# Two attention layers, each followed by a routed and shared expert feed-forward

A Trainium2 kernel in Tile, and a series of changes to it. Each change is traced through the code, then its result is given.

After the setup, a single Python loop issues the instructions in program order: each iteration emits at most one step of score maxima and one of exponentials, then takes pieces from the deques `queue`, `vector`, `moves`, `fill` and `routed_fill`, each paced by a budget. TensorE writes scores, projections and expert products into four two-bank PSUM pairs; VectorE and ScalarE evacuate them, and GpSimd does masks, scatters and gathers. Tokens are sorted by expert: `scatter` writes normalized rows into a DRAM buffer, `routed` works through its 128-row tiles with gathered expert weights, and `collect` with `combine` adds the results back into `xs`. Tile orders accesses by semaphores derived from the tiles, with queue order alone between two TensorE matmuls or transposes, and `declare_no_dep` removes an edge. Slots of each tag go to tiles in the order of their first writes, so the deques' order decides whether slots come free.

## The inputs

The reference program's inputs, by name, type and shape:

~~~text
L0_attn_a_x: float32 [2, 1024, 256]
L0_attn_a_w_qkv: float32 [256, 288]
L0_attn_a_b_qkv: float32 [288]
L0_attn_a_w_fc: float32 [256, 256]
L0_attn_a_b_fc: float32 [256]
L0_attn_b_Wq: float32 [256, 256]
L0_attn_b_Wk: float32 [256, 256]
L0_attn_b_Wv: float32 [256, 256]
L0_attn_b_Wo: float32 [256, 256]
L0_ffn_w12: float32 [8, 256, 256]
L0_ffn_w3: float32 [8, 256, 128]
L0_ffn_router_w: float32 [8, 256]
L0_ffn_expert_bias: float32 [8]
L0_ffn_sw1: float32 [1024, 256]
L0_ffn_sw2: float32 [1024, 256]
L0_ffn_sw3: float32 [256, 1024]
~~~

## The kernel

This version passes the check below.

~~~python
from collections import deque
from contextlib import ExitStack
from functools import partial
import numpy as np
import concourse.bass as bass
import concourse.tile as tile
from concourse import mybir
from concourse.masks import make_identity
from concourse._compat import with_exitstack
F32 = mybir.dt.float32
I32 = mybir.dt.int32
AF = mybir.ActivationFunctionType
ALU = mybir.AluOpType
AX = mybir.AxisListType
P = 128
BATCH, SEQ, E = 2, 1024, 256
H, D = 16, 16
NG = 4
TB = 512
NTB = BATCH * SEQ // TB
NX, HS, HR = 8, 1024, 128
NS = HS // 128
SORTED = [(1, (0,)), (1, (1,)), (1, (2,)), (1, (3,)), (3, (0, 1)), (3, (2,)), (3, (3,))]
TILES = [2 * len(tbs) * TB // 128 + NX - 1 for _, tbs in SORTED]
EC = E // P
NEG = -1e30
R_SHIFT, R_LO, R_HI = 16, 17, 18
ENGINES = {
    mybir.EngineType.PE,
    mybir.EngineType.DVE,
    mybir.EngineType.Activation,
    mybir.EngineType.Pool,
    mybir.EngineType.SP,
}
SLOPES = [0.5 ** (h * 8.0 / H) for h in range(1, H + 1)]
@with_exitstack
def tile_block(ctx: ExitStack, tc: tile.TileContext, a: dict, out: bass.AP):
    nc = tc.nc
    const = ctx.enter_context(tc.tile_pool(name="const", bufs=1))
    lnp = ctx.enter_context(tc.tile_pool(name="ln", bufs=3))
    ap = ctx.enter_context(tc.tile_pool(name="attn", bufs=2))
    dp = ctx.enter_context(tc.tile_pool(name="attn_dr", bufs=2, space=bass.MemoryType.DRAM))
    fp = ctx.enter_context(tc.tile_pool(name="ffn", bufs=2))
    pool = ctx.enter_context(tc.tile_pool(name="psum", bufs=1, space=bass.MemoryType.PSUM))
    xs = []
    for tb in range(NTB):
        t = const.tile([P, TB // P, E], F32, tag=f"x{tb}", name=f"x{tb}")
        nc.sync.dma_start(t, a["x"][tb * TB : (tb + 1) * TB, :].rearrange("(t p) d -> p t d", p=P))
        xs.append(t)
    def load(name, shape, src, eng):
        t = const.tile(shape, F32, tag=name, name=name)
        eng.dma_start(t, src)
        return t
    def rows(ap):
        return ap.rearrange("(c p) n -> p c n", p=P)
    def attention_weights(s, eng):
        w = {}
        for n in ("wk", "wv"):
            src = a[f"{s}_{n}"]
            w[n] = load(f"{s}_{n}", [P, src.shape[0] // P, src.shape[1]], rows(src), eng)
        w["bias"] = load(f"{s}_bias", list(a[f"{s}_bias"].shape), a[f"{s}_bias"], eng)
        return w
    def load_over(w, n, eng):
        src = a[f"{'ab'[w]}_{n}"]
        t = const.tile([P, src.shape[0] // P, src.shape[1]], F32, tag=n, name=f"{'ab'[w]}_{n}")
        eng.dma_start(t, rows(src))
        ws[w][n] = t
    ws = [attention_weights("a", nc.scalar), None]
    load_over(0, "wq", nc.scalar)
    load_over(0, "wo", nc.scalar)
    bv = load("a_bv", [P, D], a["a_bv"].partition_broadcast(P), nc.scalar)
    bo = load("a_bo", [P, E], a["a_bo"].partition_broadcast(P), nc.scalar)
    nc.vector.tensor_scalar(ws[0]["bias"][:, 0:NG], ws[0]["bias"][:, 0:NG], D**-0.5, None, ALU.mult)
    w_r = load("router", [P, EC, NX], rows(a["router"]), nc.gpsimd)
    e_bias = load("ebias", [P, NX], a["ebias"].partition_broadcast(P), nc.gpsimd)
    w_3 = load("w3", [P, NS, E], a["w3"], nc.gpsimd)
    ws[1] = attention_weights("b", nc.gpsimd)
    ident = const.tile([P, P], F32, tag="ident", name="ident")
    make_identity(nc, ident)
    hidden_keys = const.tile([P, TB], F32, tag="hidden", name="hidden")
    nc.gpsimd.memset(hidden_keys, 0.0)
    nc.gpsimd.affine_select(
        out=hidden_keys[:, TB - P : TB],
        in_=hidden_keys[:, TB - P : TB],
        compare_op=ALU.is_ge,
        fill=NEG,
        base=0,
        pattern=[[-1, P]],
        channel_multiplier=1,
    )
    later_keys = const.tile([P, P], F32, tag="later", name="later")
    nc.gpsimd.memset(later_keys, 0.0)
    nc.gpsimd.affine_select(
        out=later_keys,
        in_=later_keys,
        compare_op=ALU.is_ge,
        fill=NEG,
        base=0,
        pattern=[[1, P]],
        channel_multiplier=-1,
    )
    lower = const.tile([P, NX, NX], F32, tag="lower", name="lower")
    nc.gpsimd.memset(lower, 1.0)
    nc.gpsimd.affine_select(
        out=lower, in_=lower, compare_op=ALU.is_gt, fill=0.0, base=0, pattern=[[1, NX], [-1, NX]], channel_multiplier=0
    )
    before = const.tile([P, P], F32, tag="before", name="before")
    nc.gpsimd.memset(before, 1.0)
    nc.gpsimd.affine_select(
        out=before, in_=before, compare_op=ALU.is_gt, fill=0.0, base=0, pattern=[[1, P]], channel_multiplier=-1
    )
    ones = const.tile([P, P], F32, tag="ones", name="ones")
    nc.gpsimd.memset(ones, 1.0)
    NT = max(TILES)
    tile_at = const.tile([P, NT], F32, tag="tile_at", name="tile_at")
    nc.gpsimd.iota(tile_at, pattern=[[1, NT]], base=0, channel_multiplier=0, allow_small_or_imprecise_dtypes=True)
    row_at = const.tile([P, 1], F32, tag="row_at", name="row_at")
    nc.gpsimd.iota(row_at, pattern=[[0, 1]], base=0, channel_multiplier=1, allow_small_or_imprecise_dtypes=True)
    sorted_x = [dp.tile([NT * P, E], F32, tag=f"sx{i}", name=f"sx{i}", bufs=1) for i in range(2)]
    sorted_y = [dp.tile([NT * P, E], F32, tag=f"sy{i}", name=f"sy{i}", bufs=1) for i in range(2)]
    zeros = hidden_keys[:, 0:E]
    for t in sorted_x:
        nc.gpsimd.dma_start(t.rearrange("(j p) d -> p j d", p=P), zeros.unsqueeze(1).broadcast_to([P, NT, E]))
    nc.gpsimd.tensor_scalar(w_3, w_3, 0.5, None, ALU.mult)
    ps = [pool.tile([P, 2, 512], F32, tag=f"ps{i}", name=f"ps{i}") for i in range(4)]
    pairs, halves = deque(range(4)), []
    def one():
        if not halves:
            n, _ = two()
            halves.extend([(n, 0), (n, 1)])
        n, j = halves.pop(0)
        return (n, j), ps[n][:, j, :]
    def free_one(at):
        halves.insert(0, at)
        n = at[0]
        if (n, 0) in halves and (n, 1) in halves:
            halves.remove((n, 0))
            halves.remove((n, 1))
            pairs.append(n)
    turns_of = [0] * 4
    def two():
        n = pairs.popleft()
        turns_of[n] += 1
        return n, ps[n]
    def alone(at, ins):
        n, j = at
        own = ins.ins.engine
        key = f"bank{n}_{turns_of[n]}_"
        tc.add_to_no_dep_group(f"{key}{j}_{own}", ins.ins)
        for e in (mybir.EngineType.PE, mybir.EngineType.DVE, mybir.EngineType.Activation):
            if e != own:
                tc.declare_no_dep(ins.ins, group=f"{key}{1 - j}_{e}", reason="another bank of the pair")
    vector = deque()
    queue = deque()
    fill, routed_fill = deque(), deque()
    moves = deque()
    later = []
    def after(steps, f):
        later.append([steps, f])
    def chain(*steps):
        def add(i):
            if i < len(steps):
                q, f, *us = steps[i]
                f = partial(run, i, f)
                if us:
                    q.append((us[0], f))
                elif i:
                    after(0, partial(q.append, f))
                else:
                    q.append(f)
        def run(i, f):
            f()
            add(i + 1)
        add(0)
    def layernorm_pieces(s, tb, xh):
        x = xs[tb]
        nt = TB // P
        st = lnp.tile([P, nt, 6], F32, tag="st", name=f"st{s}_{tb}")
        mv = lnp.tile([P, nt, 2], F32, tag="mv", name=f"mv{s}_{tb}")
        rstd = lnp.tile([P, nt], F32, tag="rstd", name=f"rstd{s}_{tb}")
        def stats(t):
            nc.vector.bn_stats(st[:, t, :], x[:, t, :])
            nc.vector.bn_aggr(mv[:, t, :], st[:, t, :])
        ve = lnp.tile([P, nt], F32, tag="ve", name=f"ve{s}_{tb}")
        tmp = lnp.tile([P, nt], F32, tag="tmp", name=f"tmp{s}_{tb}")
        def guess():
            nc.vector.tensor_scalar(ve, mv[:, :, 1], 1e-5, None, ALU.add)
            nc.vector.tensor_scalar(rstd.bitcast(I32), ve.bitcast(I32), 1, None, ALU.arith_shift_right)
            nc.vector.tensor_scalar(
                rstd.bitcast(I32), rstd.bitcast(I32), -1.0, float(0x5F3759DF), ALU.mult, ALU.add
            )
        def newton():
            nc.vector.scalar_tensor_tensor(tmp, ve, -0.5, rstd, ALU.mult, ALU.mult)
            nc.vector.tensor_tensor(tmp, tmp, rstd, ALU.mult)
            nc.vector.scalar_tensor_tensor(rstd, tmp, 1.5, rstd, ALU.add, ALU.mult)
        def apply(t):
            h = lnp.tile([P, E], F32, tag=f"xh{s % 2}", name=f"xh{s}_{tb}_{t}", bufs=8 if s % 2 else 4)
            nc.vector.tensor_scalar(
                h, x[:, t, :], mv[:, t, 0:1], rstd[:, t : t + 1], ALU.subtract, ALU.mult
            )
            xh.append(h)
        r = [(0.55, partial(stats, t)) for t in range(nt)] + [(0.5, guess)] + [(0.5, newton)] * 3
        return r + [(0.25, partial(apply, t)) for t in range(nt)]
    xts, xhs, turning = {}, {}, []
    def turn(s, tb, c, xh):
        if c == 0:
            xts[s, tb] = lnp.tile([P, EC, TB], F32, tag=f"xt{s % 2}", name=f"xt{s}_{tb}", bufs=1 + s % 2)
        xt = xts[s, tb]
        n, pt = one()
        for t in range(TB // P):
            alone(n, nc.tensor.transpose(pt[:, t * P : (t + 1) * P], xh[t][:, c * P : (c + 1) * P], ident))
        if c == 0:
            alone(n, nc.vector.tensor_copy(xt[:, c, :], pt))
        else:
            alone(n, nc.scalar.copy(xt[:, c, :], pt))
        free_one(n)
    def normalize(s, tb, then):
        xh = xhs[s, tb] = []
        def turns():
            todo = [partial(turn, s, tb, c, xh) for c in range(EC)] + [then]
            if s % 2:
                after(0, partial(queue.extend, todo))
            else:
                turning.append(((s // 2, tb, 0), todo))
        vector.extend(layernorm_pieces(s, tb, xh) + [(0.0, turns)])
    LAG = 10
    units = [(w, tb, g4) for w in range(2) for tb in range(NTB) for g4 in range(NG)]
    qs, ks, vs, maxima = {}, {}, {}, {}
    def multi_query(w):
        return w == 0
    def key_tile(w, tb, g4):
        return ks[w, tb, 0 if multi_query(w) else g4]
    def queries(w, tb, g4):
        n, pq = one()
        for c in range(EC):
            alone(n, nc.tensor.matmul(
                pq,
                ws[w]["wq"][:, c, g4 * P : (g4 + 1) * P],
                xts[2 * w, tb][:, c, :],
                start=(c == 0),
                stop=(c == EC - 1),
            ))
        at = g4 if multi_query(w) else g4 * 2 + tb % 2
        q = ap.tile([P, TB], F32, tag="q", name=f"q{w}{tb}{g4}", bufs=5)
        qs[w, tb, g4] = q
        alone(n, nc.scalar.activation(q, pq, AF.Identity, bias=ws[w]["bias"][:, at : at + 1], scale=D**-0.5))
        free_one(n)
    def keys(w, tb, g4):
        n, pk = one()
        for c in range(EC):
            alone(n, nc.tensor.matmul(
                pk,
                ws[w]["wk"][:, c, g4 * P : (g4 + 1) * P],
                xts[2 * w, tb][:, c, :],
                start=(c == 0),
                stop=(c == EC - 1),
            ))
        k = ap.tile([P, TB], F32, tag="k", name=f"k{w}{tb}{g4}", bufs=8)
        ks[w, tb, g4] = k
        nb = ws[w]["bias"].shape[1]
        alone(n, nc.scalar.activation(k, pk, AF.Identity, bias=ws[w]["bias"][:, nb - 1 : nb]))
        free_one(n)
        if not multi_query(w):
            cols = slice(tb % 2 * TB, (tb % 2 + 1) * TB)
            for j, r in enumerate((R_LO, R_HI)):
                nc.gpsimd.dma_start(k[r:P:32, :], a["ramp"][j, cols].partition_broadcast(4))
    def values(w, tb, k0, vb, nh):
        nk = TB // P
        if k0 == 0:
            v = ap.tile([P, nk, nh, D + 1], F32, tag=f"v{w}", name=f"v{w}{tb}", bufs=3)
            nc.gpsimd.memset(v[:, :, :, D : D + 1], 1.0)
            vs[w, tb] = v
        v = vs[w, tb]
        n, pv = one()
        pv = pv[:, 0 : vb * nh * D].rearrange("p (k h d) -> p k h d", k=vb, d=D)
        for i in range(vb):
            kt = k0 + i
            for c in range(EC):
                alone(n, nc.tensor.matmul(
                    pv[:, i, :, :],
                    xts[2 * w, tb][:, c, kt * P : (kt + 1) * P],
                    ws[w]["wv"][:, c, :],
                    start=(c == 0),
                    stop=(c == EC - 1),
                ))
        if multi_query(w):
            alone(n, nc.vector.tensor_tensor(
                v[:, :, 0, 0:D], pv[:, :, 0, :], bv.unsqueeze(1).broadcast_to([P, nk, D]), ALU.add
            ))
        else:
            alone(n, nc.vector.tensor_copy(v[:, k0 : k0 + vb, :, 0:D], pv))
        free_one(n)
    def pieces(w, tb, g4):
        r = [partial(queries, w, tb, g4)]
        if not multi_query(w) or g4 == 0:
            r.append(partial(keys, w, tb, g4))
        if g4 == 0:
            nh = 1 if multi_query(w) else H
            vb = min(TB // P, TB // (nh * D))
            r += [partial(values, w, tb, k0, vb, nh) for k0 in range(0, TB // P, vb)]
        return r
    def heads(pr, lhs, l0, rhs, c0, c1):
        ns, pair = two()
        for j in range(2):
            r = slice((2 * pr + j) * 32, (2 * pr + j + 1) * 32)
            nc.tensor.matmul(pair[:, j, c0:c1], lhs[r, l0 : l0 + P], rhs[r, c0:c1], start=True, stop=True)
        return ns, pair
    def max_scores(n, t, ck, pr):
        w, tb, g4 = units[n]
        if t == ck == pr == 0:
            maxima[n] = (
                ap.tile([P, NG, TB // P], F32, tag="nm", name=f"nm{n}", bufs=3),
                ap.tile([P, NG, TB // P], F32, tag="mx", name=f"mx{n}", bufs=3),
            )
        wd = (t + 1) * P if ck == tb % 2 else TB
        return heads(pr, qs[w, tb, g4], t * P, key_tile(w, tb - tb % 2 + ck, g4), 0, wd)
    def max_read(n, t, ck, pr, ns, pair):
        w, tb, g4 = units[n]
        nm, mx = maxima[n]
        if ck == tb % 2:
            wd = (t + 1) * P
            for j in range(2):
                h = 2 * pr + j
                junk = ap.tile([P, TB], F32, tag="junk", name=f"junk{n}_{t}_{h}", bufs=1)
                nc.vector.tensor_tensor_reduce(
                    junk[:, 0:wd],
                    pair[:, j, 0:wd],
                    hidden_keys[:, TB - wd : TB],
                    -1.0,
                    -NEG,
                    ALU.add,
                    ALU.min,
                    nm[:, h, t : t + 1],
                )
        else:
            nc.vector.tensor_reduce(mx[:, 2 * pr : 2 * pr + 2, t], pair, AX.X, ALU.max, negate=True)
        pairs.append(ns)
    def max_join(n):
        nm, mx = maxima[n]
        if units[n][1] % 2 == 1:
            nc.vector.tensor_tensor(nm, nm, mx, ALU.min)
    def max_turn(n):
        w, tb, g4 = units[n]
        nm, _ = maxima.pop(n)
        bank, pm = one()
        pm = pm[0 : NG * 4, 0:P]
        alone(bank, nc.tensor.transpose(pm, nm.rearrange("p h t -> p (h t)"), ident))
        row = ap.tile([NG * 4, P], F32, tag="row", name=f"row{n}", bufs=1)
        alone(bank, nc.scalar.copy(row, pm))
        free_one(bank)
        nc.sync.dma_start(qs[w, tb, g4][R_SHIFT:P:32, :].rearrange("p (t i) -> p t i", i=P), row)
    def first_query(n, kb):
        return max(0, kb - 4 * (units[n][1] % 2)) * P
    def exp_scores(n, kb, pr):
        w, tb, g4 = units[n]
        k = key_tile(w, tb - tb % 2 + kb // 4, g4)
        return heads(pr, k, kb % 4 * P, qs[w, tb, g4], first_query(n, kb), TB)
    def exp_read(n, kb, pr, ns, pair, e):
        w, tb, g4 = units[n]
        c0 = first_query(n, kb)
        diagonal = kb >= 4 * (tb % 2)
        for j in range(2):
            if diagonal and not multi_query(w) and SLOPES[g4 * 4 + 2 * pr + j] * P > 80:
                blk = pair[:, j, c0 : c0 + P]
                nc.vector.tensor_tensor(blk, blk, later_keys, ALU.add)
        nc.scalar.activation(e[:, 2 * pr : 2 * pr + 2, c0:TB], pair[:, :, c0:TB], AF.Exp)
        pairs.append(ns)
        if diagonal:
            blk = e[:, 2 * pr : 2 * pr + 2, c0 : c0 + P]
            nc.gpsimd.affine_select(
                out=blk,
                in_=blk,
                compare_op=ALU.is_ge,
                fill=0.0,
                base=0,
                pattern=[[0, 2], [1, P]],
                channel_multiplier=-1,
            )
    parts = {}
    def weigh(n, k0, es):
        w, tb, g4 = units[n]
        v = vs[w, tb - tb % 2 + k0 // 4]
        bank, av = one()
        for i, e in enumerate(es):
            c0 = first_query(n, k0 + i)
            for g in range(4):
                alone(bank, nc.tensor.matmul(
                    av[g * 32 : g * 32 + D + 1, c0:TB],
                    v[:, i, 0 if multi_query(w) else g4 * 4 + g, :],
                    e[:, g, c0:TB],
                    start=(i == 0),
                    stop=(i == 3),
                ))
        if k0 == 0:
            u = ap.tile([P, TB], F32, tag="u", name=f"u{n}", bufs=2)
            alone(bank, nc.scalar.copy(u, av))
            parts[n] = u
        else:
            u = parts[n]
            alone(bank, nc.vector.tensor_tensor(u, u, av, ALU.add))
        free_one(bank)
        if k0 == 4 * (tb % 2):
            gather(n, parts.pop(n))
    outs, done = {}, {}
    def gather(n, u):
        w, tb, g4 = units[n]
        if g4 % 2 == 0:
            outs[w, tb] = (
                ap.tile([P, TB], F32, tag="uc", name=f"uc{n}", bufs=3),
                ap.tile([P, TB], F32, tag="rb", name=f"rb{n}", bufs=2),
            )
        uc, rb = outs[w, tb]
        den = ap.tile([P, 16], F32, tag="den", name=f"den{n}", bufs=2)
        p0 = (g4 % 2) * 64
        for g in range(4):
            nc.sync.dma_start(den[g * 32 : (g + 1) * 32, :], u[g * 32 + D : g * 32 + D + 1, :])
        for g in range(4):
            nc.sync.dma_start(uc[p0 + g * D : p0 + (g + 1) * D, :], u[g * 32 : g * 32 + D, :])
        after(2, partial(divide, n, den, uc, rb))
    def divide(n, den, uc, rb):
        w, tb, g4 = units[n]
        nc.vector.reciprocal(den, den)
        row = dp.tile([4, TB], F32, tag="dr", name=f"dr{n}", bufs=2)
        nc.sync.dma_start(row.rearrange("g (p c) -> (g p) c", c=16), den)
        p0 = (g4 % 2) * 64
        for g in range(4):
            nc.sync.dma_start(rb[p0 + g * D : p0 + (g + 1) * D, :], row[g, :].partition_broadcast(D))
        if g4 % 2 == 1:
            after(2, partial(multiply, n, uc, rb))
    def multiply(n, uc, rb):
        w, tb, g4 = units[n]
        nc.gpsimd.tensor_tensor(uc, uc, rb, ALU.mult)
        done.setdefault((w, tb), []).append(uc)
        if g4 == NG - 1:
            for t in range(0, TB // P, 2):
                queue.append(partial(project, w, tb, t))
            queue.append(partial(start_ffn, w, tb))
            if (w, tb) == (0, NTB - 1):
                queue.append(partial(load_over, 1, "wo", nc.sync))
    def project(w, tb, t0):
        n, po = one()
        po = po.rearrange("p (k d) -> p k d", k=2)
        for k in range(2):
            for g in range(2):
                alone(n, nc.tensor.matmul(
                    po[:, k, :],
                    done[w, tb][g][:, (t0 + k) * P : (t0 + k + 1) * P],
                    ws[w]["wo"][:, g, :],
                    start=(g == 0),
                    stop=(g == 1),
                ))
        x = xs[tb][:, t0 : t0 + 2, :]
        alone(n, nc.vector.tensor_tensor(x, x, po, ALU.add))
        free_one(n)
    picks, placed, scattered, collected = {}, {}, set(), set()
    def sorting(ln, tb):
        return next(f for f, (l, tbs) in enumerate(SORTED) if l == ln and tb in tbs)
    def token_tile(f, t):
        return SORTED[f][1][t * P // TB], t % (TB // P)
    def routing(ln, tb, then):
        xt = xts[ln, tb]
        nt = TB // P
        n = f"{ln}_{tb}"
        f = sorting(ln, tb)
        tbs = SORTED[f][1]
        t0 = tbs.index(tb) * nt
        if t0 == 0:
            picks[f] = (
                fp.tile([P, 2, len(tbs) * nt, NX], F32, tag="picked", name=f"picked{f}", bufs=1),
                fp.tile([P, len(tbs) * nt, NX], F32, tag="cw", name=f"cw{f}", bufs=1),
            )
        m0, m1 = (picks[f][0][:, k, t0 : t0 + nt, :] for k in range(2))
        cw = picks[f][1][:, t0 : t0 + nt, :]
        def small(x, shape):
            return fp.tile(shape, F32, tag=x, name=f"{x}{n}", bufs=1)
        sg, sel, rank, top = (small(x, [P, nt, NX]) for x in ("sg", "sel", "rank", "top"))
        tot = small("tot", [P, nt])
        full = [P, nt, NX, NX]
        gt, eq = small("gt", full), small("eq", full)
        other = sel.unsqueeze(2).broadcast_to(full)
        own = sel.unsqueeze(3).broadcast_to(full)
        def scores():
            bank, pr = one()
            pr = pr[:, 0 : nt * NX].rearrange("p (t e) -> p t e", e=NX)
            for t in range(nt):
                for c in range(EC):
                    mm = nc.tensor.matmul(
                        pr[:, t, :], xt[:, c, t * P : (t + 1) * P], w_r[:, c, :], start=(c == 0), stop=(c == EC - 1)
                    )
                    alone(bank, mm)
            alone(bank, nc.scalar.activation(sg, pr, AF.Tanh, scale=0.5))
            free_one(bank)
        def selection():
            nc.vector.tensor_scalar(sg, sg, 0.5, 0.5, ALU.mult, ALU.add)
            nc.vector.tensor_tensor(sel, sg, e_bias.unsqueeze(1).broadcast_to([P, nt, NX]), ALU.add)
        def better():
            nc.vector.tensor_tensor(gt, other, own, ALU.is_gt)
        def equal():
            nc.vector.tensor_tensor(eq, other, own, ALU.is_equal)
        def equal_before():
            nc.vector.tensor_tensor(eq, eq, lower.unsqueeze(1).broadcast_to(full), ALU.mult)
        def ranks():
            nc.vector.tensor_tensor(gt, gt, eq, ALU.add)
            nc.vector.tensor_reduce(rank, gt, AX.X, ALU.add)
        def best():
            nc.vector.tensor_scalar(m0, rank, 0.5, None, ALU.is_lt)
            nc.vector.tensor_scalar(m1, rank, 1.0, None, ALU.is_equal)
            nc.vector.scalar_tensor_tensor(top, rank, 1.5, sg, ALU.is_lt, ALU.mult)
        def shares():
            nc.vector.tensor_reduce(tot, top, AX.X, ALU.add)
            nc.vector.tensor_scalar(tot, tot, 1e-9, None, ALU.add)
            nc.vector.reciprocal(tot, tot)
            nc.vector.scalar_tensor_tensor(
                cw, top, 0.5, tot.unsqueeze(2).broadcast_to([P, nt, NX]), ALU.mult, ALU.mult
            )
        def chosen():
            then()
            vector.append((0.7, shares))
        v = [(selection, 0.35), (better, 0.45), (equal, 0.45), (equal_before, 0.45), (ranks, 0.9), (best, 0.55)]
        chain((queue, scores), *[(vector, x, us) for x, us in v], (vector, chosen, 0.0))
    counts = [const.tile([P, 2 - i, 4 + SEQ // P, NX], F32, tag=f"counts{i}", name=f"counts{i}") for i in range(2)]
    for t in counts:
        nc.gpsimd.memset(t, 0.0)
    def places(f):
        nt, NT = len(SORTED[f][1]) * TB // P, TILES[f]
        picked, cw = picks.pop(f)
        def small(x, shape):
            return fp.tile(shape, F32, tag=x, name=f"{x}{f}", bufs=1)
        both, at = small("both", [P, nt, NX]), small("at", [P, nt, NX])
        tiles, first, end = (small(x, [P, NX]) for x in ("tiles", "first", "end"))
        tiles_i = end.bitcast(I32)
        part = small("part", [P, NX, NX])
        mine = small("gt", [P, 2, nt, NX])
        row = small("row", [P, 2, nt])
        past, expert = small("eq", [P, NT, NX]), small("expert", [P, NT])
        pos = fp.tile([P, 2, nt], I32, tag="pos", name=f"pos{f}", bufs=2)
        share = fp.tile([P, 2, nt], F32, tag="share", name=f"share{f}", bufs=2)
        wrow = fp.tile([P, NT], I32, tag="wrow", name=f"wrow{f}", bufs=2)
        placed[f] = pos, share, wrow
        a0, a1 = counts
        def either():
            nc.vector.tensor_tensor(both, picked[:, 0, :, :], picked[:, 1, :, :], ALU.add)
        def counting():
            bank, pc = one()
            pc = pc[:, 0 : 2 * nt * NX]
            for k, lhs in enumerate((ones, before)):
                mm = nc.tensor.matmul(
                    pc[:, k * nt * NX : (k + 1) * nt * NX],
                    lhs,
                    both.rearrange("p t e -> p (t e)"),
                    start=True,
                    stop=True,
                )
                alone(bank, mm)
            alone(bank, nc.scalar.copy(a0[:, :, 4 : 4 + nt, :], pc.rearrange("p (k t e) -> p k t e", k=2, e=NX)))
            free_one(bank)
        def along():
            x, y = a0[:, 0, :, :], a1[:, 0, :, :]
            for d in (1, 2, 4):
                nc.vector.tensor_tensor(y[:, 4 : 4 + nt, :], x[:, 4 : 4 + nt, :], x[:, 4 - d : 4 - d + nt, :], ALU.add)
                x, y = y, x
        def tiling():
            nc.vector.tensor_scalar(tiles_i, a1[:, 0, 3 + nt, :], float(P - 1), None, ALU.add)
            nc.vector.tensor_scalar(tiles_i, tiles_i, 7, None, ALU.arith_shift_right)
            nc.vector.tensor_copy(tiles, tiles_i)
            nc.vector.tensor_tensor(at, a1[:, 0, 3 : 3 + nt, :], a0[:, 1, 4 : 4 + nt, :], ALU.add)
        def starts():
            nc.vector.tensor_tensor(part, lower, tiles.unsqueeze(1).broadcast_to([P, NX, NX]), ALU.mult)
            nc.vector.tensor_reduce(first, part, AX.X, ALU.add)
            nc.vector.scalar_tensor_tensor(
                at, first.unsqueeze(1).broadcast_to([P, nt, NX]), float(P), at, ALU.mult, ALU.add
            )
        def pick(what, to):
            nc.vector.tensor_tensor(mine, picked, what.unsqueeze(1).broadcast_to([P, 2, nt, NX]), ALU.mult)
            nc.vector.tensor_reduce(to, mine, AX.X, ALU.add)
        def rows_known():
            nc.vector.tensor_copy(pos, row)
            for t in range(nt):
                moves.append((2, partial(scatter, f, t)))
        def passed():
            nc.vector.tensor_tensor(end, first, tiles, ALU.add)
            nc.vector.tensor_tensor(
                past,
                tile_at[:, 0:NT].unsqueeze(2).broadcast_to([P, NT, NX]),
                end.unsqueeze(1).broadcast_to([P, NT, NX]),
                ALU.is_ge,
            )
        def weights():
            nc.vector.tensor_reduce(expert, past, AX.X, ALU.add)
            nc.vector.tensor_scalar(expert, expert, float(NX - 1), float(P), ALU.min, ALU.mult)
            nc.vector.tensor_scalar(wrow, expert, row_at[:, 0:1], None, ALU.add)
            moves.append((3, partial(begin_routed, f)))
        v = [(along, 0.65), (tiling, 0.7), (starts, 0.65), (partial(pick, at, row), 0.6), (rows_known, 0.2)]
        v += [(passed, 0.55), (weights, 0.6), (partial(pick, cw, share), 0.6)]
        chain((vector, either, 0.2), (queue, counting), *[(vector, x, us) for x, us in v])
    def by_row(ap):
        return bass.IndirectOffsetOnAxis(ap, 0)
    def scatter(f, t):
        pos = placed[f][0]
        tb, i = token_tile(f, t)
        h = xhs[SORTED[f][0], tb][i]
        for k in range(2):
            d = nc.gpsimd.indirect_dma_start(sorted_x[f % 2], by_row(pos[:, k, t : t + 1]), h, None)
            tc.declare_no_dep(d.ins, group=f"scatter{f}", reason="rows of one writer each")
            tc.add_to_no_dep_group(f"scatter{f}", d.ins)
            nc.gpsimd.nop()
        if t == len(SORTED[f][1]) * TB // P - 1:
            scattered.add(f)
    blocks = [(ln, tb, c) for ln in (1, 3) for tb in range(NTB) for c in range(NS)]
    loaded = {}
    def load_block(i):
        if i < len(blocks):
            w = fp.tile([P, EC, 2 * P], F32, tag="w12", name=f"w{i}", bufs=3)
            nc.sync.dma_start(w, a["w12"][i % NS])
            loaded[i] = w
    hs = {}
    def gate(i):
        ln, tb, c = blocks[i]
        load_block(i + 2)
        bank, pg = one()
        for k in range(EC):
            mm = nc.tensor.matmul(pg, loaded[i][:, k, 0:P], xts[ln, tb][:, k, :], start=(k == 0), stop=(k == EC - 1))
            alone(bank, mm)
        h = fp.tile([P, TB], F32, tag="h", name=f"h{i}", bufs=5)
        alone(bank, nc.scalar.activation(h, pg, AF.Tanh, scale=0.5))
        alone(bank, nc.vector.scalar_tensor_tensor(h, h, 1.0, pg, ALU.add, ALU.mult))
        free_one(bank)
        hs[i] = h
    def linear(i):
        ln, tb, c = blocks[i]
        w = loaded.pop(i)
        bank, pl = one()
        for k in range(EC):
            mm = nc.tensor.matmul(pl, w[:, k, P : 2 * P], xts[ln, tb][:, k, :], start=(k == 0), stop=(k == EC - 1))
            alone(bank, mm)
        alone(bank, nc.vector.tensor_tensor(hs[i], hs[i], pl, ALU.mult))
        free_one(bank)
    def shared_out(i0, t0):
        ln, tb, c0 = blocks[i0]
        bank, po = one()
        po = po.rearrange("p (k d) -> p k d", k=2)
        for k in range(2):
            cols = slice((t0 + k) * P, (t0 + k + 1) * P)
            for i in range(4):
                alone(bank, nc.tensor.matmul(po[:, k, :], hs[i0 + i][:, cols], w_3[:, c0 + i, :], start=(i == 0), stop=(i == 3)))
        x = xs[tb][:, t0 : t0 + 2, :]
        alone(bank, nc.vector.tensor_tensor(x, x, po, ALU.add))
        free_one(bank)
    turned, tile_w, tile_h = {}, {}, {}
    def group(f, g):
        return range(2 * g, min(2 * g + 2, TILES[f]))
    def fetch_weights(f, g):
        wrow = placed[f][2]
        for j in group(f, g):
            w = fp.tile([P, 3 * E], F32, tag="wt", name=f"wt{f}_{j}", bufs=4)
            nc.gpsimd.indirect_dma_start(w, None, a["w_e"], by_row(wrow[:, j : j + 1]))
            tile_w[f, j] = w
    def fetch_tokens(f, g):
        n = len(group(f, g))
        if n:
            xr = fp.tile([P, 2, E], F32, tag="xr", name=f"xr{f}_{g}", bufs=2)
            j0 = 2 * g * P
            nc.sync.dma_start(
                xr[:, 0:n, :], sorted_x[f % 2][j0 : j0 + n * P, :].rearrange("(k p) d -> p k d", p=P)
            )
            turned[f, g] = xr
    def turn_tiles(f, g):
        if 2 * g >= TILES[f]:
            return
        xr = turned[f, g]
        n = len(group(f, g))
        bank, pt = one()
        pt = pt.rearrange("p (c k i) -> p c k i", c=EC, k=2)
        for k in range(n):
            for c in range(EC):
                alone(bank, nc.tensor.transpose(pt[:, c, k, :], xr[:, k, c * P : (c + 1) * P], ident))
        xt = fp.tile([P, EC, 2, P], F32, tag="xst", name=f"xst{f}_{g}", bufs=2)
        alone(bank, nc.vector.tensor_copy(xt[:, :, 0:n, :], pt[:, :, 0:n, :]))
        free_one(bank)
        turned[f, g] = xt
    def hidden_tiles(f, g):
        xt = turned.pop((f, g))
        n = len(group(f, g))
        bank, gu = one()
        gu = gu.rearrange("p (j k i) -> p j k i", j=2, k=2)
        for k, i in enumerate(group(f, g)):
            w = tile_w[f, i]
            for j in range(2):
                for c in range(EC):
                    cols = slice(c * E + j * P, c * E + (j + 1) * P)
                    mm = nc.tensor.matmul(
                        gu[:, j, k, :], w[:, cols], xt[:, c, k, :], start=(c == 0), stop=(c == EC - 1)
                    )
                    alone(bank, mm)
        h = fp.tile([P, 2, P], F32, tag="ht", name=f"ht{f}_{g}", bufs=2)
        alone(bank, nc.scalar.activation(h[:, 0:n, :], gu[:, 0, 0:n, :], AF.Tanh, scale=0.5))
        alone(
            bank,
            nc.vector.scalar_tensor_tensor(h[:, 0:n, :], h[:, 0:n, :], 1.0, gu[:, 0, 0:n, :], ALU.add, ALU.mult),
        )
        alone(bank, nc.vector.tensor_tensor(h[:, 0:n, :], h[:, 0:n, :], gu[:, 1, 0:n, :], ALU.mult))
        free_one(bank)
        tile_h[f, g] = h
    def out_tiles(f, g):
        h = tile_h.pop((f, g))
        n = len(group(f, g))
        bank, py = one()
        py = py.rearrange("p (k d) -> p k d", k=2)
        for k, i in enumerate(group(f, g)):
            w = tile_w.pop((f, i))
            alone(bank, nc.tensor.matmul(py[:, k, :], h[:, k, :], w[:, 2 * E : 3 * E], start=True, stop=True))
        y = fp.tile([P, 2, E], F32, tag="yt", name=f"yt{f}_{g}", bufs=2)
        alone(bank, nc.scalar.copy(y[:, 0:n, :], py[:, 0:n, :]))
        free_one(bank)
        j0 = 2 * g * P
        nc.sync.dma_start(
            sorted_y[f % 2][j0 : j0 + n * P, :].rearrange("(k p) d -> p k d", p=P), y[:, 0:n, :]
        )
    def collect(f, t):
        pos = placed[f][0]
        for k in range(2):
            y = fp.tile([P, E], F32, tag="yg", name=f"yg{f}_{t}_{k}", bufs=4)
            nc.gpsimd.indirect_dma_start(y, None, sorted_y[f % 2][0 : TILES[f] * P, :], by_row(pos[:, k, t : t + 1]))
            back[f, t, k] = y
    def combine(f, t):
        share = placed[f][1]
        tb, i = token_tile(f, t)
        x = xs[tb][:, i, :]
        for k in range(2):
            nc.vector.scalar_tensor_tensor(x, back.pop((f, t, k)), share[:, k, t : t + 1], x, ALU.mult, ALU.add)
        if i == TB // P - 1:
            part_done(SORTED[f][0], tb)
    back, done_parts = {}, {}
    def part_done(ln, tb):
        done_parts[ln, tb] = done_parts.get((ln, tb), 0) + 1
        if done_parts[ln, tb] == 2:
            if ln == 1:
                normalize(2, tb, partial(ready.add, (1, tb)))
            else:
                nc.sync.dma_start(out[tb * TB : (tb + 1) * TB, :].rearrange("(t p) d -> p t d", p=P), xs[tb])
    def collect_all(f):
        nt = len(SORTED[f][1]) * TB // P
        for t in range(nt):
            moves.append((2, partial(collect, f, t)))
            if t:
                moves.append((0, partial(combine, f, t - 1)))
        moves.append((0, partial(combine, f, nt - 1)))
        moves.append((0, partial(collected.add, f)))
    ready, waiting, shared_done = set(), [], set()
    def start_ffn(w, tb):
        waiting.append((2 * w + 1, tb))
    def next_ffn():
        if waiting:
            ln, tb = waiting[0]
            n = (ln // 2) * NTB + tb
            f = sorting(ln, tb)
            if not sorting_now and (n < 2 or n - 2 in shared_done) and (f < 2 or f - 2 in collected):
                waiting.pop(0)
                normalize(ln, tb, partial(ffn, ln, tb))
    def shared_pieces(ln, tb, c0):
        i0 = ((ln // 2) * NTB + tb) * NS
        r, late = [], []
        for c in range(c0, c0 + 4):
            r += [(1.7, partial(gate, i0 + c)), (1.7, partial(linear, i0 + c))]
        return r, [(3.4, partial(shared_out, i0 + c0, t)) for t in range(0, TB // P, 2)]
    def shared_end(ln, tb):
        shared_done.add((ln // 2) * NTB + tb)
        part_done(ln, tb)
    def ffn(ln, tb):
        f = sorting(ln, tb)
        last = tb == SORTED[f][1][-1]
        routing(ln, tb, partial(places, f) if last else lambda: None)
        h0, y0 = shared_pieces(ln, tb, 0)
        h1, y1 = shared_pieces(ln, tb, 4)
        y1.append((0.0, partial(shared_end, ln, tb)))
        fill.extend(h0 + h1[:2] + y0 + h1[2:] + y1)
        if last:
            sorting_now.add(f)
    sorting_now, turned_all = set(), set()
    def begin_routed(f):
        if f and f - 1 not in turned_all:
            after(0, partial(begin_routed, f))
            return
        for g in range(2):
            fetch_weights(f, g)
        after(1, partial(begin_tokens, f))
    def begin_tokens(f):
        for g in range(2):
            fetch_tokens(f, g)
        sorting_now.remove(f)
        after(2, partial(routed, f))
    def routed(f):
        ng = (TILES[f] + 1) // 2
        def step(g):
            if g > 0:
                out_tiles(f, g - 1)
                fetch_weights(f, g + 1)
            if g < ng:
                turn_tiles(f, g + 1)
                fetch_tokens(f, g + 2)
                hidden_tiles(f, g)
        routed_fill.append((0.5, partial(turn_tiles, f, 0)))
        for g in range(ng + 1):
            routed_fill.append((3.0 if g < ng else 0.9, partial(step, g)))
        routed_fill.append((0.0, partial(turned_all.add, f)))
        routed_fill.append((0.0, partial(after, 0, partial(collect_all, f))))
    turn_of = [0]
    def fill_piece():
        turn_of[0] += 1
        q = (fill, routed_fill)[turn_of[0] % 2]
        return (q or fill or routed_fill).popleft()
    def added_bias(tb):
        nc.gpsimd.tensor_tensor(xs[tb], xs[tb], bo.unsqueeze(1).broadcast_to([P, TB // P, E]), ALU.add)
        ready.add((0, tb))
    max_steps, exp_steps = [], []
    for n, (w, tb, g4) in enumerate(units):
        max_steps += [(n, t, ck) for t in range(TB // P) for ck in range(tb % 2 + 1)]
        exp_steps += [(n, kb) for kb in range(4 * (tb % 2) + 4)]
    def prepare(n):
        queue.extend(pieces(*units[n]))
        if units[n] == (0, NTB - 1, NG - 1):
            queue.append(partial(load_over, 1, "wq", nc.sync))
        queue.append(partial(prepared.add, n))
    RATE, SPREAD = 2.0, 16
    VECTOR = 0.8
    MOVES = 3
    prepared, ended = set(), {}
    with tc.manual_schedule(engines=ENGINES):
        load_block(0)
        load_block(1)
        normalize(0, 0, partial(added_bias, 0))
        while vector:
            vector.popleft()[1]()
        asked, normed = 0, 1
        ending, es = None, []
        im = ix = i = 0
        credit = spare = 0.0
        total = len(max_steps)
        while ix < total or later or queue or vector or fill or routed_fill or waiting or moves:
            m = x = None
            if im < total and max_steps[im][0] in prepared:
                m = max_steps[im]
                im += 1
            lag = im - ix > LAG or im == total or not m
            if ix < im and lag and ended.get(exp_steps[ix][0], i) <= i - 2:
                x = exp_steps[ix]
                ix += 1
            got = [(max_scores(*m, half) if m else None, exp_scores(*x, 1 - half) if x else None) for half in range(2)]
            if x:
                es.append(ap.tile([P, 4, TB], F32, tag="e", name=f"e{ix}", bufs=4))
            for half in range(2):
                if x:
                    exp_read(*x, 1 - half, *got[half][1], es[-1])
                if m:
                    max_read(*m, half, *got[half][0])
            unit_ends = m and (im == total or max_steps[im][0] != m[0])
            if unit_ends:
                max_join(m[0])
            cur = max_steps[im - 1][0] if im else -1
            busy = 1 if m or x else 4
            for half in range(2):
                if turning and asked < len(units) and turning[0][0] == units[asked]:
                    queue.extend(turning.pop(0)[1])
                if asked < len(units) and asked <= cur + 1 and units[asked][:2] in ready:
                    prepare(asked)
                    asked += 1
                if normed < NTB and cur >= 0 and units[cur][:2] == (0, normed - 1):
                    normalize(0, normed, partial(added_bias, normed))
                    normed += 1
                spare = min(spare + busy * VECTOR, 2 * busy * VECTOR)
                while vector and spare > 0:
                    us, f = vector.popleft()
                    f()
                    spare -= us
                for _ in range(busy):
                    if queue:
                        queue.popleft()()
                next_ffn()
            room = busy * MOVES
            while moves and room > 0:
                n, f = moves.popleft()
                f()
                room -= n
            rate = min(max(sum(us for us, _ in [*fill, *routed_fill]) / SPREAD, RATE), 2 * RATE)
            credit = min(credit + rate, 2 * rate)
            while (fill or routed_fill) and credit > 0:
                us, f = fill_piece()
                f()
                credit -= us
            if ending is not None:
                max_turn(ending)
                ended[ending] = i
            ending = m[0] if unit_ends else None
            if x and x[1] % 4 == 3:
                weigh(x[0], x[1] - 3, es)
                es = []
            for y in [y for y in later if y[0] <= 0]:
                later.remove(y)
                y[1]()
            for y in later:
                y[0] -= 1
            i += 1
        assert not es and len(pairs) == 4
def _heads_cols(w):
    r = np.zeros((w.shape[0], H, 32), np.float32)
    r[:, :, :D] = w.reshape(w.shape[0], H, D)
    return r.reshape(w.shape[0], H * 32)
def _arrays(i):
    i = {k: np.asarray(v) for k, v in i.items()}
    a = {}
    a["x"] = i["L0_attn_a_x"].reshape(BATCH * SEQ, E)
    w, bias = i["L0_attn_a_w_qkv"], i["L0_attn_a_b_qkv"]
    a["a_wq"] = _heads_cols(w[:, :E])
    wk = np.zeros((E, 4, 32), np.float32)
    wk[:, :, :D] = w[:, None, E : E + D]
    a["a_wk"] = wk.reshape(E, P)
    a["a_wv"] = w[:, E + D :]
    a["a_wo"] = i["L0_attn_a_w_fc"]
    a["a_bv"], a["a_bo"] = bias[E + D :], i["L0_attn_a_b_fc"]
    def quadrants(rows):
        return np.concatenate([rows, np.zeros((4, 32 - rows.shape[1]), np.float32)], 1).reshape(P)
    one = np.zeros((4, 32), np.float32)
    one[:, R_SHIFT] = 1.0
    cols = [quadrants(x) for x in bias[:E].reshape(NG, 4, D)]
    key = one.copy()
    key[:, :D] = bias[E : E + D]
    a["a_bias"] = np.stack([*cols, key.reshape(P)], 1)
    a["b_wq"] = _heads_cols(i["L0_attn_b_Wq"].T)
    a["b_wk"] = _heads_cols(i["L0_attn_b_Wk"].T)
    a["b_wv"] = i["L0_attn_b_Wv"].T
    a["b_wo"] = i["L0_attn_b_Wo"].T
    slope = np.array(SLOPES, np.float32).reshape(NG, 4)
    cols = np.zeros((NG, 2, 4, 32), np.float32)
    cols[:, 0, :, R_LO] = slope
    cols[:, 1, :, R_HI] = slope
    a["b_bias"] = np.concatenate([cols.reshape(-1, P).T, one.reshape(P, 1)], 1)
    pos = np.arange(SEQ)
    a["ramp"] = np.stack([pos - TB // 2, pos - TB - TB // 2]).astype(np.float32)
    a["router"] = i["L0_ffn_router_w"].T
    a["ebias"] = i["L0_ffn_expert_bias"]
    def gated(gate, lin):
        w = np.stack([gate, lin], 1).transpose(0, 3, 1, 2).reshape(-1, EC, P, 2 * P)
        return w.transpose(0, 2, 1, 3)
    a["w12"] = gated(i["L0_ffn_sw1"].reshape(NS, P, E), i["L0_ffn_sw2"].reshape(NS, P, E))
    a["w3"] = i["L0_ffn_sw3"].T.reshape(NS, P, E).transpose(1, 0, 2)
    w = gated(i["L0_ffn_w12"][:, :HR], i["L0_ffn_w12"][:, HR:]).reshape(NX, P, 2 * E)
    a["w_e"] = np.concatenate([w, i["L0_ffn_w3"].transpose(0, 2, 1)], 2).reshape(NX * P, 3 * E)
    return {k: np.ascontiguousarray(v) for k, v in a.items()}
def kernel(**inputs):
    import concourse.bacc as bacc
    from concourse.bass_utils import run_bass_kernel_spmd
    nc = bacc.Bacc("TRN2", target_bir_lowering=False, num_devices=1)
    arrays, args = {}, {}
    for name, v in _arrays(inputs).items():
        arrays[f"in_{name}_dram"] = v
        args[name] = nc.dram_tensor(f"in_{name}_dram", v.shape, mybir.dt.from_np(v.dtype), kind="ExternalInput").ap()
    out = nc.dram_tensor("out_0_dram", (BATCH * SEQ, E), F32, kind="ExternalOutput").ap()
    with tile.TileContext(nc) as tc:
        tile_block(tc, args, out)
    r = run_bass_kernel_spmd(nc, [arrays], core_ids=[0])
    return r.results[0]["out_0_dram"].reshape(BATCH, SEQ, E)
~~~

## The check

Each version is built for the chip and then run in the instruction-level simulator with its race detector on. The run must end, and the outputs must be finite and agree with the reference within bounds. A version can fail by a data race (a PSUM bank conflict among them), a semaphore race, a deadlock, NaN or inf, wrong values, a read of memory that it has not written, or a refusal by the build. The simulator fills memory that was never written with NaN and refuses most reads of bytes that still belong to an earlier tile. Tile gives a tile its slot at its first write; tiles of one tag take their slots in the order in which the code first writes them, while other ready work may be reordered; a deadlock over slots is found when the kernel is built.

## Change 1, to the kernel above

This one passes the check and is taken as given; a later change starts from it.

~~~diff
--- before.py
+++ after.py
@@ -836,7 +836,7 @@
         im = ix = i = 0
         credit = spare = 0.0
         total = len(max_steps)
-        while ix < total or later or queue or vector or fill or routed_fill or waiting or moves:
+        while ix < total or later or queue or vector or fill or waiting or moves:
             m = x = None
             if im < total and max_steps[im][0] in prepared:
                 m = max_steps[im]
~~~

## Change 2, to the kernel above

~~~diff
--- before.py
+++ after.py
@@ -123,19 +123,25 @@
         nc.gpsimd.dma_start(t.rearrange("(j p) d -> p j d", p=P), zeros.unsqueeze(1).broadcast_to([P, NT, E]))
     nc.gpsimd.tensor_scalar(w_3, w_3, 0.5, None, ALU.mult)
     ps = [pool.tile([P, 2, 512], F32, tag=f"ps{i}", name=f"ps{i}") for i in range(4)]
-    pairs, halves = deque(range(4)), []
+    pairs, halves, returned = deque(range(4)), [], set()
     def one():
         if not halves:
-            n, _ = two()
+            n = pairs.popleft()
             halves.extend([(n, 0), (n, 1)])
         n, j = halves.pop(0)
         return (n, j), ps[n][:, j, :]
     def free_one(at):
-        halves.insert(0, at)
-        n = at[0]
-        if (n, 0) in halves and (n, 1) in halves:
-            halves.remove((n, 0))
-            halves.remove((n, 1))
+        returned.add(at)
+        n, j = at
+        if (n, 1 - j) in returned:
+            returned.difference_update([(n, 0), (n, 1)])
+            pairs.append(n)
+    def whole():
+        if halves:
+            returned.add(halves.pop())
+            n = max(returned)[0]
+            assert returned == {(n, 0), (n, 1)}
+            returned.clear()
             pairs.append(n)
     turns_of = [0] * 4
     def two():
@@ -355,7 +361,7 @@
         w, tb, g4 = units[n]
         k = key_tile(w, tb - tb % 2 + kb // 4, g4)
         return heads(pr, k, kb % 4 * P, qs[w, tb, g4], first_query(n, kb), TB)
-    def exp_read(n, kb, pr, ns, pair, e):
+    def exp_read(n, kb, pr, ns, pair, e, by_banks):
         w, tb, g4 = units[n]
         c0 = first_query(n, kb)
         diagonal = kb >= 4 * (tb % 2)
@@ -363,7 +369,11 @@
             if diagonal and not multi_query(w) and SLOPES[g4 * 4 + 2 * pr + j] * P > 80:
                 blk = pair[:, j, c0 : c0 + P]
                 nc.vector.tensor_tensor(blk, blk, later_keys, ALU.add)
-        nc.scalar.activation(e[:, 2 * pr : 2 * pr + 2, c0:TB], pair[:, :, c0:TB], AF.Exp)
+        if by_banks:
+            for j in range(2):
+                alone((ns, j), nc.scalar.activation(e[:, 2 * pr + j, c0:TB], pair[:, j, c0:TB], AF.Exp))
+        else:
+            nc.scalar.activation(e[:, 2 * pr : 2 * pr + 2, c0:TB], pair[:, :, c0:TB], AF.Exp)
         pairs.append(ns)
         if diagonal:
             blk = e[:, 2 * pr : 2 * pr + 2, c0 : c0 + P]
@@ -845,12 +855,13 @@
             if ix < im and lag and ended.get(exp_steps[ix][0], i) <= i - 2:
                 x = exp_steps[ix]
                 ix += 1
+            whole()
             got = [(max_scores(*m, half) if m else None, exp_scores(*x, 1 - half) if x else None) for half in range(2)]
             if x:
                 es.append(ap.tile([P, 4, TB], F32, tag="e", name=f"e{ix}", bufs=4))
             for half in range(2):
                 if x:
-                    exp_read(*x, 1 - half, *got[half][1], es[-1])
+                    exp_read(*x, 1 - half, *got[half][1], es[-1], half == 0)
                 if m:
                     max_read(*m, half, *got[half][0])
             unit_ends = m and (im == total or max_steps[im][0] != m[0])
~~~

PSUM halves are now handed out in sequence and returned through `returned` and `whole`, and half of the exponentials read bank by bank under `alone`. Two things are to be checked: whether the `turns_of` keys in `alone` leave every needed dependency on `e`, `u` and `xst` in force, and whether `whole` and `free_one` return a pair only when both its halves are free.

The bankwise exponentials are those of `pr` 1; the `pr` 0 activation follows them on ScalarE, a strict FIFO, without `alone`, and `weigh` reads its columns first, so `e` is covered. `u` is added to after matmuls that read an `e` written behind its copy. Another draw lies between `turn_tiles(f, g)` and `hidden_tiles(f, g)`. `free_one` returns a pair only with the other half in `returned`, and `whole` asserts both.

Halves are now drawn `(n, 0)`, then `(n, 1)`, under one `turns_of` value. `fill` holds `linear(i0 + 7)` directly before `shared_out(i0 + 4, 0)`. When `linear` draws `(n, 0)` and the next draw, in the same iteration, is that of `shared_out`, the VectorE `tensor_tensor(hs[i], hs[i], pl, ALU.mult)` of `linear` joins `{key}0_` for VectorE, and the `shared_out` matmuls on `(n, 1)` declare no dependency on that group.

The declaration names an instruction and a group, not a tensor, so it takes away the edge through `hs` too. Of the products in `hs`, the latest that the matmul at `i` 2 waits for is that of `linear(i0 + 6)`, earlier on VectorE. TensorE then reads the last `h` with nothing ordering it against the product's write: a race on a chip too.

Verdict: it fails with a data race.

Result: the version failed with a data race.

~~~text
RaceCondition: Single-core race (core 0)
WRITE(h31_6721) without proper synchronization with prior op READ(h31_6721) which is PE instruction #2603, but this WRITE is only synchronized with PE instructions through #2599.
Prior Instruction I-6751 :  PE Matmult out=[dt.float32@ps3_144_set+512:[[1024, 128], [1, 256]]] in=[dt.float32@w3_99_set+1792:[[2048, 128], [1, 256]], dt.float32@h31_6721_set:[[512, 128], [1, 128]]] start_tensor_calc=False stop_tensor_calc=True tile_size=(128, 128) tile_position=(0, 0) 
Current Instruction I-6747 : DVE TensorTensor wait:S[PE_49]>=2599 out=[dt.float32@h31_6721_set:[[512, 128], [1, 512]]] in=[dt.float32@h31_6721_set:[[512, 128], [1, 512]], dt.float32@ps3_144_set:[[1024, 128], [1, 512]]] op=AluOpType.mult  update:S[DVE_49]++1
~~~

## Change 3, on top of change 1

~~~diff
--- before.py
+++ after.py
@@ -20,7 +20,7 @@
 NTB = BATCH * SEQ // TB
 NX, HS, HR = 8, 1024, 128
 NS = HS // 128
-SORTED = [(1, (0,)), (1, (1,)), (1, (2,)), (1, (3,)), (3, (0, 1)), (3, (2,)), (3, (3,))]
+SORTED = [(1, (0,)), (1, (1,)), (1, (2, 3)), (3, (0, 1)), (3, (2,)), (3, (3,))]
 TILES = [2 * len(tbs) * TB // 128 + NX - 1 for _, tbs in SORTED]
 EC = E // P
 NEG = -1e30
@@ -152,7 +152,7 @@
                 tc.declare_no_dep(ins.ins, group=f"{key}{1 - j}_{e}", reason="another bank of the pair")
     vector = deque()
     queue = deque()
-    fill, routed_fill = deque(), deque()
+    fill = deque()
     moves = deque()
     later = []
     def after(steps, f):
@@ -162,12 +162,7 @@
             if i < len(steps):
                 q, f, *us = steps[i]
                 f = partial(run, i, f)
-                if us:
-                    q.append((us[0], f))
-                elif i:
-                    after(0, partial(q.append, f))
-                else:
-                    q.append(f)
+                q.append((us[0], f) if us else f)
         def run(i, f):
             f()
             add(i + 1)
@@ -219,7 +214,7 @@
         def turns():
             todo = [partial(turn, s, tb, c, xh) for c in range(EC)] + [then]
             if s % 2:
-                after(0, partial(queue.extend, todo))
+                queue.extend(todo)
             else:
                 turning.append(((s // 2, tb, 0), todo))
         vector.extend(layernorm_pieces(s, tb, xh) + [(0.0, turns)])
@@ -589,7 +584,7 @@
             nc.vector.tensor_reduce(expert, past, AX.X, ALU.add)
             nc.vector.tensor_scalar(expert, expert, float(NX - 1), float(P), ALU.min, ALU.mult)
             nc.vector.tensor_scalar(wrow, expert, row_at[:, 0:1], None, ALU.add)
-            moves.append((3, partial(begin_routed, f)))
+            moves.append((4, partial(begin_routed, f)))
         v = [(along, 0.65), (tiling, 0.7), (starts, 0.65), (partial(pick, at, row), 0.6), (rows_known, 0.2)]
         v += [(passed, 0.55), (weights, 0.6), (partial(pick, cw, share), 0.6)]
         chain((vector, either, 0.2), (queue, counting), *[(vector, x, us) for x, us in v])
@@ -720,7 +715,7 @@
         pos = placed[f][0]
         for k in range(2):
             y = fp.tile([P, E], F32, tag="yg", name=f"yg{f}_{t}_{k}", bufs=4)
-            nc.gpsimd.indirect_dma_start(y, None, sorted_y[f % 2][0 : TILES[f] * P, :], by_row(pos[:, k, t : t + 1]))
+            nc.gpsimd.indirect_dma_start(y, None, sorted_y[f % 2], by_row(pos[:, k, t : t + 1]))
             back[f, t, k] = y
     def combine(f, t):
         share = placed[f][1]
@@ -754,7 +749,7 @@
             ln, tb = waiting[0]
             n = (ln // 2) * NTB + tb
             f = sorting(ln, tb)
-            if not sorting_now and (n < 2 or n - 2 in shared_done) and (f < 2 or f - 2 in collected):
+            if not rest and (n < 2 or n - 2 in shared_done) and (f < 2 or f - 2 in collected):
                 waiting.pop(0)
                 normalize(ln, tb, partial(ffn, ln, tb))
     def shared_pieces(ln, tb, c0):
@@ -773,23 +768,23 @@
         h0, y0 = shared_pieces(ln, tb, 0)
         h1, y1 = shared_pieces(ln, tb, 4)
         y1.append((0.0, partial(shared_end, ln, tb)))
-        fill.extend(h0 + h1[:2] + y0 + h1[2:] + y1)
-        if last:
-            sorting_now.add(f)
-    sorting_now, turned_all = set(), set()
+        if f < len(SORTED) - 1:
+            fill.extend(h0 + h1[:2] + y0 + h1[2:] + y1)
+            if last:
+                rest[f] = deque()
+        else:
+            fill.extend(h0 + h1[:2] + y0)
+            rest[f] = deque(h1[2:] + y1)
+    rest, turned_all = {}, set()
     def begin_routed(f):
         if f and f - 1 not in turned_all:
             after(0, partial(begin_routed, f))
             return
         for g in range(2):
             fetch_weights(f, g)
-        after(1, partial(begin_tokens, f))
-    def begin_tokens(f):
-        for g in range(2):
             fetch_tokens(f, g)
-        sorting_now.remove(f)
-        after(2, partial(routed, f))
-    def routed(f):
+        after(3, partial(routed, f, rest.pop(f)))
+    def routed(f, between):
         ng = (TILES[f] + 1) // 2
         def step(g):
             if g > 0:
@@ -799,16 +794,14 @@
                 turn_tiles(f, g + 1)
                 fetch_tokens(f, g + 2)
                 hidden_tiles(f, g)
-        routed_fill.append((0.5, partial(turn_tiles, f, 0)))
+        fill.append((0.5, partial(turn_tiles, f, 0)))
         for g in range(ng + 1):
-            routed_fill.append((3.0 if g < ng else 0.9, partial(step, g)))
-        routed_fill.append((0.0, partial(turned_all.add, f)))
-        routed_fill.append((0.0, partial(after, 0, partial(collect_all, f))))
-    turn_of = [0]
-    def fill_piece():
-        turn_of[0] += 1
-        q = (fill, routed_fill)[turn_of[0] % 2]
-        return (q or fill or routed_fill).popleft()
+            fill.append((3.0 if g < ng else 0.9, partial(step, g)))
+            if between:
+                fill.append(between.popleft())
+        fill.extend(between)
+        fill.append((0.0, partial(turned_all.add, f)))
+        fill.append((0.0, partial(after, 1, partial(collect_all, f))))
     def added_bias(tb):
         nc.gpsimd.tensor_tensor(xs[tb], xs[tb], bo.unsqueeze(1).broadcast_to([P, TB // P, E]), ALU.add)
         ready.add((0, tb))
@@ -821,8 +814,8 @@
         if units[n] == (0, NTB - 1, NG - 1):
             queue.append(partial(load_over, 1, "wq", nc.sync))
         queue.append(partial(prepared.add, n))
-    RATE, SPREAD = 2.0, 16
-    VECTOR = 0.8
+    RATE, SPREAD = 1.7, 20
+    VECTOR = 0.6
     MOVES = 3
     prepared, ended = set(), {}
     with tc.manual_schedule(engines=ENGINES):
@@ -845,6 +838,7 @@
             if ix < im and lag and ended.get(exp_steps[ix][0], i) <= i - 2:
                 x = exp_steps[ix]
                 ix += 1
+            import builtins as _b; _c='B' if m and x else 'M' if m else 'X' if x else '-'; _b.print('~'+(_c if fill else _c.lower().replace('-','_')), flush=True)
             got = [(max_scores(*m, half) if m else None, exp_scores(*x, 1 - half) if x else None) for half in range(2)]
             if x:
                 es.append(ap.tile([P, 4, TB], F32, tag="e", name=f"e{ix}", bufs=4))
@@ -881,10 +875,10 @@
                 n, f = moves.popleft()
                 f()
                 room -= n
-            rate = min(max(sum(us for us, _ in [*fill, *routed_fill]) / SPREAD, RATE), 2 * RATE)
+            rate = min(max(sum(us for us, _ in fill) / SPREAD, RATE), 2 * RATE)
             credit = min(credit + rate, 2 * rate)
-            while (fill or routed_fill) and credit > 0:
-                us, f = fill_piece()
+            while fill and credit > 0:
+                us, f = fill.popleft()
                 f()
                 credit -= us
             if ending is not None:
~~~

Layer 1's last two sortings are merged, `routed_fill` is folded into `fill`, `rest` replaces `sorting_now`, and pacing, deferrals and a trace print change. Two things are to be checked: whether `rest` holds `next_ffn` back until a sorting's `xh1` tiles and `picks` have been used, and whether `collect`, now naming all of `sorted_y[f % 2]`, reads only rows that `out_tiles` wrote for `f`.

`ffn` sets `rest[f]` at a sorting's last block, and `next_ffn` tests `not rest`, which is false while the key exists, even with an empty deque. Only `begin_routed` pops it, and that entry stands in `moves` behind all scatters of `f`. `(1, (2, 3))` fills the eight `xh1` slots with 2 x 4 tiles, and the next `apply` is issued after the scatters that read them. `pick(cw, share)` enters `vector` as soon as `weights` returns, ahead of the next layernorm pieces, so the single `picked` and `cw` slots are read before their next first writes. Inside `(1, (2, 3))` and `(3, (0, 1))` the chains of two blocks share the one slot of `gt` and of `eq`; the later block's 32 exp steps lie between them, against 3.15 of vector work in a chain. While `begin_routed` waits on `turned_all`, `fill` drains by itself, and the loop tests `fill`.

A row in `pos` is `first * 128` plus a place within its expert. With 1024 or 2048 picks over eight experts, the rounded-up tiles number at most 15 or 23, which is `TILES[f]`. `out_tiles` writes every row of those tiles, and `collect_all` is queued behind the last step. The gather reads only rows named by `pos`; the rows beyond are in the source range but not fetched.

Verdict: it passes the check.

Result: the version passed the check.

## Change 4, on top of change 3

~~~diff
--- before.py
+++ after.py
@@ -152,7 +152,7 @@
                 tc.declare_no_dep(ins.ins, group=f"{key}{1 - j}_{e}", reason="another bank of the pair")
     vector = deque()
     queue = deque()
-    fill = deque()
+    fill, routed_fill = deque(), deque()
     moves = deque()
     later = []
     def after(steps, f):
@@ -775,11 +775,8 @@
         else:
             fill.extend(h0 + h1[:2] + y0)
             rest[f] = deque(h1[2:] + y1)
-    rest, turned_all = {}, set()
+    rest = {}
     def begin_routed(f):
-        if f and f - 1 not in turned_all:
-            after(0, partial(begin_routed, f))
-            return
         for g in range(2):
             fetch_weights(f, g)
             fetch_tokens(f, g)
@@ -800,7 +797,6 @@
             if between:
                 fill.append(between.popleft())
         fill.extend(between)
-        fill.append((0.0, partial(turned_all.add, f)))
         fill.append((0.0, partial(after, 1, partial(collect_all, f))))
     def added_bias(tb):
         nc.gpsimd.tensor_tensor(xs[tb], xs[tb], bo.unsqueeze(1).broadcast_to([P, TB // P, E]), ALU.add)
~~~

The `turned_all` set and the wait on it in `begin_routed` are removed, and an unused `routed_fill` deque is declared. Two things are to be checked: whether the `fill` pieces of sorting `f - 1` have made all their `wt` fetches before `begin_routed(f)` claims `wt` slots, and whether the `xr` tiles of `f` are first written after those of `f - 1`, with their slots released by earlier pieces.

`step(g)` in `fill` calls `fetch_weights(f, g + 1)`, so a sorting's last fetch, of group `ng - 1`, sits in `step(ng - 2)`, with two steps behind it. `begin_routed` comes through `moves` and now consults nothing about `fill`. `(3, (0, 1))` has 23 tiles, twelve groups and 37.4 of cost in `fill`, behind what is left of the 40.8 of block 1's shared pieces, while `rate` is capped at 3.4 per iteration. Block 2's attention has only 16 exp steps, so `begin_routed` for `(3, (2,))` runs with `step(10)` still queued.

With `step(9)` done, the four `wt` slots hold groups 9 and 10; an earlier moment closes the same circle on an earlier group. The new sorting's four tiles are first written ahead of group 11's one. `out_tiles` of group 9 in `step(10)` and of group 10 in `step(11)` free two slots each, and all four go to the new sorting. Group 11's tile needs a slot that only the new sorting's `out_tiles` frees; that is issued behind `hidden_tiles` of `step(11)`, which needs group 11's weights. The circle is closed.

`fetch_tokens(f, g + 2)` runs one group further ahead: `step(9)` has claimed the last `xr`, and `turn_tiles` in steps 9 and 10 frees both slots, so `xr` holds. `wt` does not.

Verdict: it deadlocks.

Result: the version deadlocked.

~~~text
DeadlockException: Deadlock detected!
Tile wt3_22_8873 (needed by I-8876, InstDMACopy from kernel.py::651) is waiting for a slot of tag 'wt' of pool 'ffn' (bufs=4); all of that tag's slots are held by wt4_0_8848, wt4_1_8852, wt4_2_8858, wt4_3_8862.
If the tiles on a line above must be live at the same time, raise bufs= for their tag or give some of them another tag.
  line 948, in kernel: with tile.TileContext(nc) as tc:
~~~

## Change 5, to the kernel above

~~~diff
--- before.py
+++ after.py
@@ -162,12 +162,7 @@
             if i < len(steps):
                 q, f, *us = steps[i]
                 f = partial(run, i, f)
-                if us:
-                    q.append((us[0], f))
-                elif i:
-                    after(0, partial(q.append, f))
-                else:
-                    q.append(f)
+                q.append((us[0], f) if us else f)
         def run(i, f):
             f()
             add(i + 1)
@@ -219,7 +214,7 @@
         def turns():
             todo = [partial(turn, s, tb, c, xh) for c in range(EC)] + [then]
             if s % 2:
-                after(0, partial(queue.extend, todo))
+                queue.extend(todo)
             else:
                 turning.append(((s // 2, tb, 0), todo))
         vector.extend(layernorm_pieces(s, tb, xh) + [(0.0, turns)])
~~~

`chain` now appends each next step to its queue at once, and `turns` extends `queue` directly, where `counting` and the pieces of `turns` had been deferred through `after(0, ...)`. Two things are to be checked: whether each piece that enters `queue` or `vector` earlier still follows the instructions that write its inputs, such as `xh` and `both`, and whether first writes of `xt1`, `gt` and `eq` tiles still follow the previous tiles' last reads.

`run` calls `f()` and only then `add(i + 1)`, so a step enters its deque after the previous step's instructions are issued. `either` writes `both` before `counting` is appended, and `counting` writes `a0` before `along`. `turns` is the last layernorm piece, behind four `apply` pieces in the FIFO `vector`, so all four `xh` tiles are written before `queue.extend(todo)`; in `todo`, `then` follows both `turn` calls. `after(0, ...)` had run at the end of the same iteration, so a piece enters its deque less than one iteration earlier.

`xt1` has two slots, and tile `n` takes that of `n - 2`. `next_ffn` requires `n - 2 in shared_done`, set by the last of that block's 21 `fill` pieces, behind every `gate` and `linear`; its `scores` went through `queue` earlier. `gt` and `eq` have one slot: `ranks` reads both before `pick` writes `mine` and `passed` writes `past`. From the last `ffn` call of a sorting on, the next sorting waits until `begin_tokens` clears `sorting_now`; `pick(cw, share)` already stands in `vector` ahead of its pieces. Within `(3, (0, 1))`, 32 exp steps separate the blocks, against 3.15 of vector work.

Verdict: it passes the check.

Result: the version passed the check.
